# A change to a kernel

A Trainium2 kernel in raw Bass. Each change is traced through the code before it is run; then its result is given, and at the end why.

## The inputs

From the reference program:

~~~python
kernel_name = 'mk_prb_d2_jaxref_r8_96c548'
~~~

The reference program's inputs, by name, type and shape:

~~~text
L0_attn_x: float32 [4, 256, 256]
L0_attn_A_log: float32 [256, 16]
L0_attn_D: float32 [256]
L0_attn_W_x: float32 [96, 256]
L0_attn_W_dt: float32 [256, 64]
L0_attn_b_dt: float32 [256]
L0_ffn_W1: float32 [1024, 256]
L0_ffn_W2: float32 [256, 1024]
L0_ffn_W3: float32 [1024, 256]
L1_attn_c_attn_w: float32 [256, 768]
L1_attn_c_attn_b: float32 [768]
L1_attn_c_proj_w: float32 [256, 256]
L1_attn_c_proj_b: float32 [256]
L1_attn_cam_gate: float32 [128]
L1_attn_cam_w0: float32 [1]
L1_attn_cam_w1: float32 [1]
L1_ffn_W1: float32 [8, 256, 512]
L1_ffn_b1: float32 [8, 512]
L1_ffn_W2: float32 [8, 512, 512]
L1_ffn_b2: float32 [8, 512]
L1_ffn_W3: float32 [8, 512, 256]
L1_ffn_b3: float32 [8, 256]
L1_ffn_Wg: float32 [256, 8]
L1_ffn_bg: float32 [8]
~~~

## The kernel

This version passes the check below. Parts that the changes do not touch are left out, as marked.

~~~python
from contextlib import ExitStack
import concourse.bass as bass
from concourse import mybir
F32 = mybir.dt.float32
BF16 = mybir.dt.bfloat16
I32 = mybir.dt.int32
U32 = mybir.dt.uint32
ALU = mybir.AluOpType
ACT = mybir.ActivationFunctionType
AX = mybir.AxisListType
P = 128
BATCH, SEQ, D = 4, 256, 256
TOK = BATCH * SEQ
NT = TOK // P
DH = D // P
NS, RANK = 16, 64
H0 = 1024
HC = H0 // P
QT_ = 4
QW = TOK // QT_
UNITS = NS * DH
UPQ = UNITS // QT_
NE, HM = 8, 512
KM = HM // P
MT = 2 * NT + NE - 1
BANK_OF_QK = (0, 1, 2, 3, 4, 5, 0, 1)
EPS = 1e-5
SCALE = 0.25
V_BDT, V_D, V_ALOG, V_QKB, V_GATE, V_W0, V_W1, V_B1, V_B2, V_WG, V_END = (
# ... lines 30 to 33 left out
def build(nc, x, wx, wdt, w1, w3, w2, vecs, rows, consts, bconsts, sel, cattn, cproj,
          mw1, mw2, mw3, b3, zeros, home_of, no_home, out):
    assert UPQ == HC and UNITS == QT_ * UPQ
    with ExitStack() as ctx:
        def sb(name, shape, dt=F32):
            return ctx.enter_context(nc.sbuf_tensor(name, shape, dt))
        def sem(name):
            return ctx.enter_context(nc.semaphore(name))
# ... lines 42 to 49 left out
        loan2 = moe_w2[:, 6:8].rearrange("p e k n -> p (e k n)")
        ffn_out = loan2[:, 0:2048].rearrange("p (k t) -> p k t", k=DH)
# ... lines 52 to 57 left out
        nrmT = sb("nrmT", [P, DH, TOK])
        area_c = sb("area_c", [P, 2048])
        nrm = area_c[:].rearrange("p (t d) -> p t d", t=NT)
        yacc = area_c[:].rearrange("p (k t) -> p k t", k=DH)
        area_d = sb("area_d", [P, 2048])
        delta = area_d[:].rearrange("p (k t) -> p k t", k=DH)
        qT = area_d[:].rearrange("p (k t) -> p k t", k=DH)
        area_e = sb("area_e", [P, 2048])
        du = area_e[:].rearrange("p (k t) -> p k t", k=DH)
        kT = area_e[:].rearrange("p (k t) -> p k t", k=DH)
        area_f = sb("area_f", [P, 2048])
        decay = area_f[:].rearrange("p (i t) -> p i t", i=2)
        val = area_f[:].rearrange("p (t d) -> p t d", t=NT)
        area_g = sb("area_g", [P, 2048])
        state = area_g[:].rearrange("p (i t) -> p i t", i=2)
        ctxT = area_g[:].rearrange("p (k t) -> p k t", k=DH)
        area_h = sb("area_h", [P, 2048])
        bc_split = area_h[:, 0:512].bitcast(BF16)
        wx_sb = area_h[:, 512:832].rearrange("p (k m) -> p k m", k=DH)
        wdt_sb = area_h[0:RANK, 832:1088]
        cattn_sb = sb("cattn_sb", [P, DH, 3 * D + NE])
        cproj_sb = sb("cproj_sb", [P, DH, D])
        vec = sb("vec", [P, V_END])
# ... lines 81 to 88 left out
        ln_v = sb("ln_v", [P, NT])
        ln_s = sb("ln_s", [P, NT])
        ln_r = sb("ln_r", [P, NT])
        ln_t = sb("ln_t", [P, NT])
        gw = [area_g[:, 64 * i:64 * i + 64].rearrange("p (t e) -> p t e", e=NE) for i in range(8)]
        logit, expd, first, second, keyed, comb, place, tmp64 = gw
        hits = area_g[:, 512:512 + MT * NE].rearrange("p (m e) -> p m e", e=NE)
        g8 = [area_g[:, 768 + 8 * i:776 + 8 * i] for i in range(10)]
        top, esum, keymax, top2, e2, ones8, tiles8, upto8, base8, slotf = g8
        tile_int = area_g[:, 860:868].bitcast(I32)
        owner_f = area_g[:, 872:872 + MT]
# ... lines 100 to 105 stand in the diff
        b3_sb = cattn_sb[0:NE].rearrange("p k n -> p (k n)")[:, TOK:TOK + D]
        probs = area_h[:].rearrange("p (b i t) -> p b i t", b=BATCH, i=2)
        probsT = nrmT[:].rearrange("p k t -> p (k t)").rearrange("p (b k t) -> p b k t", b=BATCH, k=2)
        smax = sb("smax", [P, 2, BATCH, 2])
# ... lines 110 to 116 stand in the diff
        raw2 = area_d[:, 1024:1536]
        yout = area_d[:, 1536:1792]
        h1T = area_e[:, 0:512].rearrange("p (k t) -> p k t", k=KM)
        h2T = area_e[:, 512:1024].rearrange("p (k t) -> p k t", k=KM)
# ... lines 121 to 127 stand in the diff
            return psum[:, i:i + n, :].rearrange("p b n -> p (b n)")
        L = {n: sem(f"load_{n}") for n in ("x", "x2", "wx", "wdt", "w1", "w3", "w2", "vec", "row", "cst", "bcst", "sel",
                                           "cattn", "cproj", "zero", "mw1", "mw2", "mw1_late", "mw2_late", "mw3", "b3", "home", "no_home")}
        dve_chain, act_chain, pool_chain = sem("dve_chain"), sem("act_chain"), sem("pool_chain")
        out_done = sem("out_done")
        stats_done = sem("stats_done")
        var_ready, sqrt_ready, nrm_ready, nrmT_ready = (
            sem("var_ready"), sem("sqrt_ready"), sem("nrm_ready"), sem("nrmT_ready"))
        turned = sem("turned")
        fly_ready, had_ready, down_ready = sem("fly_ready"), sem("had_ready"), sem("down_ready")
        rank_ready, rank_copied, bc_ready, bc_done = sem("rank_ready"), sem("rank_copied"), sem("bc_ready"), sem("bc_done")
# ... lines 139 to 158 stand in the diff
            sem("scores_ready"), sem("bias_ready"), sem("exp_done"), sem("probs_ready"), sem("probsT_ready"),
            sem("probsT_done"))
        context_ready, tanh_done, query_done, ctx_done = (
            sem("context_ready"), sem("tanh_done"), sem("query_done"), sem("ctx_done"))
        x_loaded, x_turned, xT_ready, l1_ready, r1_ready, t1_ready, h1_ready = (
            sem("x_loaded"), sem("x_turned"), sem("xT_ready"), sem("l1_ready"), sem("r1_ready"), sem("t1_ready"),
            sem("h1_ready"))
        l2_ready, r2_ready, t2_ready, h2_ready, l3_ready, y_ready, y_stored = (
            sem("l2_ready"), sem("r2_ready"), sem("t2_ready"), sem("h2_ready"), sem("l3_ready"), sem("y_ready"),
            sem("y_stored"))
        picked_ready = [sem(f"picked_ready{g}") for g in range(NT // 2)]
        proj_ready, first_added, out_ready = sem("proj_ready"), sem("first_added"), sem("out_ready")
        block = ctx.enter_context(nc.Block())
        def attention_steps():
            return [[(s // 3, s % 3, b) for b in range(BATCH) for s in [d - b // 2] if 0 <= s < 6]
                    for d in range(BATCH // 2 + 5)]
        def nth(which, b):
            turns = sorted((3 * p + i // 2, i, p) for p in range(2) for i in range(BATCH))
            return turns.index((3 * which + b // 2, b, which)) + 1
        def n_of(q, c):
            return q * (UPQ // DH) + c // DH
        @block.sync
        def _(sp):
            x_t = x.rearrange("(t p) d -> p t d", p=P)
# ... lines 183 to 191 stand in the diff
            sp.dma_start(row[:], rows).then_inc(L["row"], 16)
            sp.dma_start(cattn_sb[:, :, 0:3 * D], cattn.rearrange("(k p) n -> p k n", p=P)).then_inc(L["cattn"], 16)
            sp.dma_start(cproj_sb[:], cproj.rearrange("(k p) n -> p k n", p=P)).then_inc(L["cproj"], 16)
            e1 = mw1.rearrange("e (k p) n -> p e k n", p=P)
            e2_ = mw2.rearrange("e (k p) n -> p e k n", p=P)
            e3 = mw3.rearrange("e (k p) n -> p e k n", p=P)
            sp.dma_start(xbuf, zeros).then_inc(L["zero"], 16)
            sp.dma_start(home_buf, no_home).then_inc(L["no_home"], 16)
            sp.dma_start(home_sb[:], home_of).then_inc(L["home"], 16)
# ... lines 201 to 203 left out
            sp.wait_ge(hid_used, UNITS + 2)
            sp.wait_ge(b_ready, UNITS)
            sp.wait_ge(c_ready, UNITS)
            for e in (6, 7):
# ... lines 208 to 237 stand in the diff
                sp.dma_start(picked[0][:, 2 * g:2 * g + 2, :], y_t[:, 0, 2 * g:2 * g + 2, :]).then_inc(picked_ready[g], 16)
            out_t = out.rearrange("(t p) d -> p t d", p=P)
            for g in range(NT // 2):
                sp.wait_ge(out_ready, 2 * g + 2)
# ... lines 242 to 244 left out
        def _(pool):
# ... lines 246 to 248 left out
            nc.gpsimd.memset(bc_split[96:128, :], 0.0).then_inc(hid_ready, 2)
            pool.wait_ge(hid_ready, 2)
# ... lines 251 to 253 left out
            for stage, half in enumerate((1, 2, 4)):
                a = src.rearrange("p (g two n) -> p g two n", two=2, n=half * D)
                o = dst.rearrange("p (g two n) -> p g two n", two=2, n=half * D)
                if stage:
                    pool.wait_ge(fly_ready, 2 * stage)
# ... lines 259 to 270 stand in the diff
                nc.gpsimd.tensor_tensor(g[:, 0:QW], g[:, 0:QW], g[:, QW:2 * QW], ALU.mult).then_inc(prod_done, 1)
# ... lines 272 to 335 stand in the diff
            act.wait_ge(decay_zero, 1)
            act.wait_ge(delta_ready, 1)
            def decays(q, c):
                act.wait_ge(scan_done, q * UPQ + c + 1)
                nc.scalar.activation(decay[:, c % 2, :].rearrange("p (b t) -> p b t", b=BATCH)[:, :, 1:SEQ],
                                     delta[:, c % 2, :].rearrange("p (b t) -> p b t", b=BATCH)[:, :, 1:SEQ],
                                     ACT.Exp, scale=amat[:, bass.ds((c % DH) * NS + n_of(q, c), 1)]).then_inc(decay_ready, 1)
            def unit(q, c, last_quarter):
                u = q * UPQ + c
                if not (last_quarter and c == UPQ - 1):
                    decays(*((q, c + 1) if c + 1 < UPQ else (q + 1, 0)))
                act.wait_ge(up_ready, u + 1)
                act.wait_ge(hid_ready, u + 1)
                nc.scalar.copy(gl[c % 2], bank(6)).then_inc(up_read, 1)
                nc.scalar.activation(th[c % 2], bank(6)[:, 0:QW], ACT.Tanh, scale=0.5).then_inc(up_read, 1)
                act.wait_ge(up_read, 2 * u + 4)
                nc.scalar.add(th[c % 2], th[c % 2], 1.0).then_inc(th_ready, 1)
            def quarter(q, last_quarter):
                for c in range(UPQ):
                    unit(q, c, last_quarter)
# ... lines 356 to 361 stand in the diff
            quarter(QT_ - 1, True)
            act.wait_ge(var_ready, 2)
            nc.scalar.activation(ln_s[:], ln_v[:], ACT.Sqrt).then_inc(sqrt_ready, 1)
            for g in (0, 2):
                act.wait_ge(turned, 4 + g + 1)
                nc.scalar.copy(nrmT[:, g // 2, 0:512], bank(g)).then_inc(nrmT_ready, 1)
            def qk_out(g):
# ... lines 369 to 371 left out
                nc.scalar.activation(dst, bank(BANK_OF_QK[g]), ACT.Identity, bias=vec[:, V_QKB + m:V_QKB + m + 1]).then_inc(qk_done, 1)
            act.wait_ge(soft_in, 1)
            nc.scalar.activation(expd, logit, ACT.Exp).then_inc(soft_out, 1)
# ... lines 375 to 377 left out
            nc.scalar.activation(e2, top2, ACT.Exp).then_inc(e2_ready, 1)
# ... lines 379 to 382 left out
            nc.scalar.copy(combT, bank(4, 2)[0:NE, :]).then_inc(combT_done, 1)
            for steps in attention_steps():
                for which, step, b in steps:
                    a_bank, b_bank = (2 * b, 2 * b + 1) if which == 0 else (2 * b + 1, 2 * b)
                    if step == 0:
                        act.wait_ge(bias_ready, nth(which, b))
                        for i in range(2):
                            nc.scalar.activation(probs[:, b, i, :], bank(a_bank)[:, SEQ * i:SEQ * i + SEQ], ACT.Exp,
                                                 bias=smax[:, which, b, i:i + 1], scale=SCALE,
                                                 accum_out=ssum[:, which, b, i:i + 1]).then_inc(exp_done, 1)
                    if step == 1:
                        act.wait_ge(probsT_ready, nth(which, b))
                        nc.scalar.copy(probsT[:, b].rearrange("p k t -> p (k t)"), bank(b_bank)).then_inc(probsT_done, 1)
                    if step == 2 and which == 0:
                        act.wait_ge(context_ready, nth(0, b))
                        nc.scalar.activation(probs[:, b, 0, :], bank(a_bank)[:, 0:SEQ], ACT.Tanh,
                                             scale=vec[:, V_GATE:V_GATE + 1]).then_inc(tanh_done, 1)
                    if step == 2 and which == 1:
                        act.wait_ge(context_ready, nth(1, b))
                        act.wait_ge(slots_ready, 2)
# ... lines 403 to 405 left out
            def gelus(src, dst, bias_col, e, done):
                for k in range(KM):
                    last = nc.scalar.activation(dst[:, k, :], bank(src)[:, P * k:P * k + P], ACT.Gelu,
                                                bias=vec[:, bass.ds(bias_col + KM * e + k, 1)])
# ... lines 410 to 431 left out
            act.wait_ge(y_stored, 16 * MT)
# ... lines 433 to 435 left out
        def _(pe):
            pe.wait_ge(L["cst"], 16)
            def turn_tiles(phase):
                for g in range(4):
                    k, th4 = g // 2, g % 2
                    for j in range(4):
                        t = 4 * th4 + j
                        if k == 0:
                            pe.wait_ge(nrm_ready, phase * NT + t + 1)
                        last = nc.tensor.transpose(bank(g)[:, P * j:P * j + P], nrm[:, t, P * k:P * k + P], ident)
                    last.then_inc(turned, 1)
# ... lines 447 to 459 stand in the diff
                for t in range(2):
# ... lines 461 to 469 stand in the diff
                    last = nc.tensor.matmul(bank(b + t), sel_w[:, bass.ds(which * NS + n, 1), :].rearrange("p s m -> p (s m)"),
                                            bc_split[:, 512 * t:512 * t + 512], start=True, stop=True)
                return last
            def up(q, c):
                for i, w in enumerate((gate_w, lin_w)):
                    for k in range(DH):
                        last = nc.tensor.matmul(bank(6)[:, QW * i:QW * i + QW], w[:, k, P * c:P * c + P],
                                                nrmT[:, k, bass.ds(q * QW, QW)], start=(k == 0), stop=(k == DH - 1))
# ... lines 478 to 481 left out
            pe.wait_ge(hid_ready, 2)
            pe.wait_ge(bc_done, 5)
            pe.wait_ge(z_read, 4)
# ... lines 485 to 493 left out
            def unit(q, c, last_quarter):
                u = q * UPQ + c
                left = UPQ - 1 - c if last_quarter else UPQ
                if left >= 2:
                    q2, c2 = ahead(q, c, 2)
                    pe.wait_ge(scan_done, u + 3)
                    select(2 * (c2 % 2), 0, n_of(q2, c2)).then_inc(b_ready, 1)
                pe.wait_ge(hid_ready, u + 3)
                if c == 0:
                    pe.wait_ge(acc_free, q + 1)
                for k in range(DH):
                    last = nc.tensor.matmul(bank(7)[:, QW * k:QW * k + QW], down_w[:, D * c + P * k:D * c + P * k + P], hid[c % 2],
                                            start=(c == 0 and k == 0), stop=(c == UPQ - 1), skip_group_check=True)
                last.then_inc(hid_used, 1)
                if left >= 1:
                    q1, c1 = ahead(q, c, 1)
                    pe.wait_ge(yc_done, u + 1)
                    select(4, 1, n_of(q1, c1)).then_inc(c_ready, 1)
                if left >= 2:
                    pe.wait_ge(up_read, 2 * u + 6)
                    up(q2, c2).then_inc(up_ready, 1)
            with pe.Fori(0, QT_ - 1) as q:
                for c in range(UPQ):
                    unit(q, c, False)
# ... lines 518 to 524 stand in the diff
                if j % 2:
                    last.then_inc(back_ready, 1)
            pe.wait_ge(x1_ready, NT)
            turn_tiles(1)
            pe.wait_ge(nrmT_ready, 8)
            pe.wait_ge(L["cattn"], 16)
            pe.wait_ge(v_done, 1)
            for t in range(NT):
                for k in range(DH):
                    last = nc.tensor.matmul(bank(t)[:, 0:D + NE], nrmT[:, k, P * t:P * t + P],
                                            cattn_sb[:, k, 2 * D:3 * D + NE], start=(k == 0), stop=(k == DH - 1))
                last.then_inc(v_ready, 1)
            def qk(g):
                m, t = g // 2, g % 2
                pe.wait_ge(v_done, 1 + BANK_OF_QK[g] + 1)
# ... lines 540 to 550 left out
            pe.wait_ge(v_done, 1 + NT)
# ... lines 552 to 576 left out
            for steps in attention_steps():
                for which, step, b in steps:
                    a, o = (bank(2 * b), bank(2 * b + 1)) if which == 0 else (bank(2 * b + 1), bank(2 * b))
                    tokens = slice(SEQ * b, SEQ * b + SEQ)
                    if step == 0:
                        if which == 0 and b == 2:
                            pe.wait_ge(combT_done, 1)
                        if which == 0 and b == 3:
                            pe.wait_ge(slots_ready, 1)
# ... lines 586 to 625 left out
            def turn(src, dst, need, ready, m):
# ... lines 627 to 629 left out
                last.then_inc(ready, 1)
# ... lines 631 to 645 left out
            def loaded(*names):
                for n in names:
                    pe.wait_ge(L[n], 16 * {"mw1": 6, "mw2": 6, "mw1_late": 2, "mw3": NE, "mw2_late": 2}[n])
# ... lines 649 to 681 left out
        def _(dve):
            chain = [0]
            def link(ins):
                chain[0] += 1
                ins.then_inc(dve_chain, 1)
                dve.wait_ge(dve_chain, chain[0])
            def normalise(phase):
# ... lines 689 to 691 left out
                link(ins)
                nc.vector.tensor_scalar(ln_v[:], mv[:, :, 1], EPS, None, ALU.add).then_inc(var_ready, 1)
                dve.wait_ge(sqrt_ready, phase + 1)
                link(nc.vector.reciprocal(ln_r[:], ln_s[:]))
                link(nc.vector.tensor_tensor(ln_t[:], ln_r[:], ln_r[:], ALU.mult))
                link(nc.vector.tensor_tensor(ln_t[:], ln_t[:], ln_v[:], ALU.mult))
                link(nc.vector.tensor_scalar(ln_t[:], ln_t[:], -0.5, 1.5, ALU.mult, ALU.add))
                link(nc.vector.tensor_tensor(ln_r[:], ln_r[:], ln_t[:], ALU.mult))
# ... lines 700 to 712 stand in the diff
                if t == 4:
                    dve.wait_ge(L["x2"], 16)
                nc.vector.bn_stats(st6[:, t, :], res[:, t, :]).then_inc(stats_done, 1)
            normalise(0)
# ... lines 717 to 725 stand in the diff
            nc.vector.tensor_copy(bc_split[32:64, :], area_e[32:64, 0:TOK]).then_inc(bc_done, 1)
            nc.vector.tensor_copy(bc_split[64:96, :], area_e[64:96, 0:TOK]).then_inc(bc_done, 1)
# ... lines 728 to 752 stand in the diff
                b = bank(2 * (c % 2), 2)
                nc.vector.tensor_tensor(b, du[:, c % DH, :], b, ALU.mult).then_inc(bx_done, 1)
            nc.vector.memset(ln_t[:, 0:1], 0.0).then_inc(scan_done, 2)
            nc.vector.memset(ln_t[:, 1:2], 0.0).then_inc(hid_used, 2)
            nc.vector.memset(ln_t[:, 2:3], 0.0).then_inc(up_read, 2)
            nc.vector.memset(ln_t[:, 3:4], 0.0).then_inc(acc_free, 1)
            product(0, 0)
            def unit(q, c, last_quarter):
                u = q * UPQ + c
                dve.wait_ge(bx_done, u + 1)
                dve.wait_ge(decay_ready, u + 1)
                dve.wait_ge(y_added, u + 1)
                nc.vector.tensor_tensor_scan(state[:, c % 2, :], decay[:, c % 2, :], bank(2 * (c % 2), 2), 0.0,
                                             ALU.mult, ALU.add).then_inc(scan_done, 1)
                if not (last_quarter and c == UPQ - 1):
                    product(*((q, c + 1) if c + 1 < UPQ else (q + 1, 0)))
                dve.wait_ge(scan_done, u + 3)
                dve.wait_ge(c_ready, u + 1)
                nc.vector.tensor_tensor(state[:, c % 2, :], state[:, c % 2, :], bank(4, 2), ALU.mult).then_inc(yc_done, 1)
            with dve.Fori(0, QT_ - 1) as q:
                for c in range(UPQ):
# ... lines 774 to 779 stand in the diff
                    nc.vector.bn_stats(st6[:, t, :], res[:, t, :]).then_inc(stats_done, 1)
            for g in range(4):
                dve.wait_ge(back_ready, g + 1)
                nc.vector.tensor_tensor(res[:, 2 * g:2 * g + 2, :].rearrange("p t d -> p (t d)"),
                                        res[:, 2 * g:2 * g + 2, :].rearrange("p t d -> p (t d)"), bank(g), ALU.add).then_inc(x1_ready, 2)
# ... lines 785 to 788 left out
            for g in (1, 3):
                dve.wait_ge(turned, 4 + g + 1)
                nc.vector.tensor_copy(nrmT[:, g // 2, 512:1024], bank(g)).then_inc(nrmT_ready, 1)
# ... lines 792 to 795 left out
            for t in range(NT):
                dve.wait_ge(v_ready, t + 1)
                nc.vector.tensor_tensor(logit[:, t, :], bank(t)[:, D:D + NE], row[:, R_BG:R_BG + NE],
                                        ALU.add).then_inc(dve_chain, 1)
                chain[0] += 1
                nc.vector.tensor_tensor(val[:, t, :], bank(t)[:, 0:D], row[:, R_VB:R_VB + D], ALU.add).then_inc(v_done, 1)
            dve.wait_ge(dve_chain, chain[0])
# ... lines 803 to 817 left out
            nc.vector.tensor_tensor(mask[:], first, second, ALU.add).then_inc(mask_ready, 1)
# ... lines 819 to 824 left out
            nc.vector.tensor_tensor(comb, comb, tmp64, ALU.add).then_inc(comb_ready, 1)
# ... lines 826 to 836 left out
            for k, choice in enumerate((first, second)):
                link(nc.vector.tensor_tensor(tmp64, choice, place, ALU.mult))
                link(nc.vector.tensor_reduce(slotf, tmp64, AX.X, ALU.add))
                ins = nc.vector.tensor_copy(slot[:, k, :], slotf)
                if k == 0:
                    link(ins)
                else:
                    ins.then_inc(slots_ready, 1)
            link(nc.vector.tensor_tensor(hits, upto8.unsqueeze(1).to_broadcast([P, MT, NE]),
                                         cst[:, C_TILE:C_TILE + MT].unsqueeze(2).to_broadcast([P, MT, NE]), ALU.is_le))
            link(nc.vector.tensor_reduce(owner_f, hits, AX.X, ALU.add))
# ... lines 848 to 853 stand in the diff
                    if step == 0:
                        src = bank(2 * b + which).rearrange("p (i t) -> p i t", i=2)
                        dve.wait_ge(scores_ready, nth(which, b))
                        link(nc.vector.tensor_reduce(smax[:, which, b, :], src, AX.X, ALU.max))
                        nc.vector.tensor_scalar(smax[:, which, b, :], smax[:, which, b, :], -SCALE, None,
                                                ALU.mult).then_inc(bias_ready, 1)
# ... lines 860 to 867 left out
                for which, step, b in steps:
                    if step == 2 and which == 0:
                        dve.wait_ge(tanh_done, b + 1)
                        q0 = qT[:, 0, SEQ * b:SEQ * b + SEQ]
                        nc.vector.scalar_tensor_tensor(q0, probs[:, b, 0, :], lw[:, 1:2], q0, ALU.mult, ALU.add).then_inc(query_done, 1)
            nc.vector.memset(ln_t[:, 5:6], 0.0).then_inc(y_ready, 1)
            def x_out(m, first_tile):
# ... lines 875 to 877 left out
                nc.vector.tensor_copy(xT.rearrange("p k t -> p (k t)"), bank(0)[:, 0:D]).then_inc(xT_ready, 1)
            def raw_out(dst, src, product, used, done, m, first_tile):
                dve.wait_ge(product, m + 1)
                if not first_tile:
                    dve.wait_ge(used, m)
# ... lines 883 to 889 stand in the diff
                if not first_tile:
                    y_out(m - 1)
                if left >= 2:
                    raw_out(raw1, 1, l1_ready, t1_ready, r1_ready, m + 2, False)
                if left >= 3:
                    x_out(m + 3, False)
            def add_projection(b):
                dve.wait_ge(proj_ready, b + 1)
                both = res[:, 2 * b:2 * b + 2, :].rearrange("p t d -> p (t d)")
                nc.vector.tensor_tensor(both, both, bank(2 * b), ALU.add).then_inc(proj_added, 1)
# ... lines 900 to 915 left out
            dve.wait_ge(proj_added, BATCH)
            for g in range(NT // 2):
                dve.wait_ge(picked_ready[g], 32)
                for k in range(2):
                    if k:
                        dve.wait_ge(first_added, 2 * g + 2)
                    for t in (2 * g, 2 * g + 1):
                        nc.vector.scalar_tensor_tensor(res[:, t, :], picked[k][:, t, :], gain[:, k, t:t + 1], res[:, t, :],
                                                       ALU.mult, ALU.add).then_inc((first_added, out_ready)[k], 1)
def _layouts(v):
# ... lines 926 to 929 left out
    cols = lambda a: a.reshape(-1, P).T
    attn_b = f("L1_attn_c_attn_b")
    one = lambda n: np.broadcast_to(f(n).reshape(1, 1), (P, 1))
    vecs = np.concatenate([
# ... lines 934 to 946 left out
    sel = np.zeros((P, 2 * NS, P), np.uint16)
# ... lines 948 to 950 left out
    return {
        "x": f("L0_attn_x").reshape(TOK, D), "wx": np.concatenate([wx[:RANK].T, bc, bc, bc], axis=1),
        "wdt": f("L0_attn_W_dt").T, "w1": f("L0_ffn_W1").T, "w3": f("L0_ffn_W3").T, "w2": f("L0_ffn_W2").T,
        "vecs": vecs, "rows": np.broadcast_to(rows[None], (P, R_END)), "consts": consts, "bconsts": bconsts,
        "sel": sel.reshape(P, -1), "cattn": f("L1_attn_c_attn_w"), "cproj": f("L1_attn_c_proj_w"),
# ... lines 956 to 962 stand in the diff
    import concourse.bacc as bacc
    from concourse.bass_utils import run_bass_kernel_spmd
    nc = bacc.Bacc("TRN2", target_bir_lowering=False, num_devices=1)
    arrays = {f"in_{n}": np.ascontiguousarray(a) for n, a in _layouts(inputs).items()}
    args = [nc.dram_tensor(n, a.shape, mybir.dt.from_np(a.dtype), kind="ExternalInput").ap() for n, a in arrays.items()]
    result = nc.dram_tensor("out_0", (TOK, D), F32, kind="ExternalOutput").ap()
    build(nc, *args, result)
    got = run_bass_kernel_spmd(nc, [arrays], core_ids=[0]).results[0]["out_0"]
    return got.reshape(BATCH, SEQ, D)
~~~

## The check

Each version is built for the chip and then run in the instruction-level simulator with its race detector on. The run must end, and the outputs must be finite and agree with the reference within bounds. A version can fail by a data race, a semaphore race, a deadlock, NaN or inf, wrong values, a read of memory that it has not written, or a refusal by the build. The simulator fills memory that was never written with NaN and refuses most reads of bytes that still belong to an earlier tile.

## Change 1, to the kernel above

~~~diff
--- before.py
+++ after.py
@@ -100,6 +100,7 @@
         mask = sb("mask", [P, NT, NE], BF16)
         gain = sb("gain", [P, 2, NT])
         slot = sb("slot", [P, 2, NT], U32)
+        home_slot = sb("home_slot", [P, 2, NT], U32)
         owner = sb("owner", [P, MT], I32)
         lw = sb("lw", [P, 2])
         combT = cattn_sb[0:NE].rearrange("p k n -> p (k n)")[:, 0:TOK]
@@ -110,7 +111,9 @@
         ssum = sb("ssum", [P, 2, BATCH, 2])
         sinv = sb("sinv", [P, 2, BATCH, 2])
         home_sb = sb("home_sb", [P, 2 * NT], I32)
+        homes = sb("homes_sb", [P, MT], I32)
         home = sb("home", [P, 1], I32)
+        home_seen = sb("home_seen", [P, 1], I32)
         xin = sb("xin", [P, D])[:]
         xT = sb("xT", [P, D])[:].rearrange("p (k t) -> p k t", k=DH)
         raw1 = area_d[:, 512:1024]
@@ -121,7 +124,7 @@
         picked = [area_c[:].rearrange("p (t d) -> p t d", t=NT),
                   nrmT[:].rearrange("p k t -> p (k t)").rearrange("p (t d) -> p t d", t=NT)]
         xbuf = nc.dram_tensor("dispatched", (MT * P, D), F32, kind="Internal").ap()
-        home_buf = nc.dram_tensor("homes", (MT * P, 1), I32, kind="Internal").ap()
+        home_buf = nc.dram_tensor("homes", (P * MT, 1), I32, kind="Internal").ap()
         ybuf = nc.dram_tensor("expert_rows", (2 * TOK + MT * P, D), F32, kind="Internal").ap()
         psum = ctx.enter_context(nc.psum_tensor("psum", [P, 8, 512], F32))
         def bank(i, n=1):
@@ -139,20 +142,20 @@
         z_ready, absexp_done, onepl_done, log_done, amat_ready, delta_ready, z_read = (
             sem("z_ready"), sem("absexp_done"), sem("onepl_done"), sem("log_done"), sem("amat_ready"),
             sem("delta_ready"), sem("z_read"))
-        decay_zero, yinit_done = sem("decay_zero"), sem("yinit_done")
+        decay_zero, less_lost = sem("decay_zero"), sem("less_lost")
         b_ready, c_ready, decay_ready = sem("b_ready"), sem("c_ready"), sem("decay_ready")
         bx_done, scan_done, yc_done, y_added = sem("bx_done"), sem("scan_done"), sem("yc_done"), sem("y_added")
         up_ready, up_read, th_ready, prod_done, hid_ready, hid_used, acc_free = (
             sem("up_ready"), sem("up_read"), sem("th_ready"), sem("prod_done"), sem("hid_ready"), sem("hid_used"),
             sem("acc_free"))
-        sumT_ready, back_ready, x1_ready = sem("sumT_ready"), sem("back_ready"), sem("x1_ready")
+        sumT_ready, late_sumT_ready, back_ready, x1_ready = sem("sumT_ready"), sem("late_sumT_ready"), sem("back_ready"), sem("x1_ready")
         z2_ready, lw_ready = sem("z2_ready"), sem("lw_ready")
         logits_ready, soft_in, soft_out, top2_ready, e2_ready, mask_ready, prefix_ready, slots_ready = (
             sem("logits_ready"), sem("soft_in"), sem("soft_out"), sem("top2_ready"), sem("e2_ready"),
             sem("mask_ready"), sem("prefix_ready"), sem("slots_ready"))
         owner_ready, comb_ready, combT_ready, combT_done = (
             sem("owner_ready"), sem("comb_ready"), sem("combT_ready"), sem("combT_done"))
-        scattered, homes_scattered, home_loaded = sem("scattered"), sem("homes_scattered"), sem("home_loaded")
+        scattered, homes_scattered, homes_loaded, home_ready = sem("scattered"), sem("homes_scattered"), sem("homes_loaded"), sem("home_ready")
         bias_added, proj_added = sem("bias_added"), sem("proj_added")
         qk_ready, qk_done, v_ready, v_done = sem("qk_ready"), sem("qk_done"), sem("v_ready"), sem("v_done")
         scores_ready, bias_ready, exp_done, probs_ready, probsT_ready, probsT_done = (
@@ -183,9 +186,9 @@
             sp.dma_start(res[:, 0:4, :], x_t[:, 0:4, :]).then_inc(L["x"], 16)
             sp.dma_start(res[:, 4:8, :], x_t[:, 4:8, :]).then_inc(L["x2"], 16)
             sp.dma_start(cst[:], consts).then_inc(L["cst"], 16)
+            sp.dma_start(vec[:], vecs).then_inc(L["vec"], 16)
             sp.dma_start(wx_sb, wx.rearrange("(k p) m -> p k m", p=P)).then_inc(L["wx"], 16)
             sp.dma_start(wdt_sb, wdt).then_inc(L["wdt"], 16)
-            sp.dma_start(vec[:], vecs).then_inc(L["vec"], 16)
             sp.dma_start(gate_w, w1.rearrange("(k p) h -> p k h", p=P)).then_inc(L["w1"], 16)
             sp.dma_start(lin_w, w3.rearrange("(k p) h -> p k h", p=P)).then_inc(L["w3"], 16)
             sp.dma_start(bcst[:], bconsts.bitcast(BF16)).then_inc(L["bcst"], 16)
@@ -208,30 +211,24 @@
                 sp.dma_start(moe_w1[:, e], e1[:, e]).then_inc(L["mw1_late"], 16)
             for e in range(NE):
                 sp.dma_start(moe_w3[:, e], e3[:, e]).then_inc(L["mw3"], 16)
-            sp.wait_ge(sumT_ready, 4)
+            sp.wait_ge(sumT_ready, 2)
+            sp.wait_ge(late_sumT_ready, 2)
             for e in (6, 7):
                 sp.dma_start(moe_w2[:, e], e2_[:, e]).then_inc(L["mw2_late"], 16)
             sp.wait_ge(qk_ready, 8)
             sp.dma_start(b3_sb, b3).then_inc(L["b3"], 16)
             def load_x(m):
                 sp.dma_start(xin, xbuf[bass.ds(m * P, P), :]).then_inc(x_loaded, 16)
-            def load_home(m):
-                sp.dma_start(home[:], home_buf[bass.ds(m * P, P), :]).then_inc(home_loaded, 16)
             sp.wait_ge(scattered, 16 * 2 * NT)
             load_x(0)
             for m in (1, 2, 3):
                 sp.wait_ge(x_turned, m)
                 load_x(m)
             sp.wait_ge(homes_scattered, 16 * 2 * NT)
-            load_home(0)
+            sp.dma_start(homes[:], home_buf.rearrange("(p m) one -> p (m one)", p=P)).then_inc(homes_loaded, 16)
             with sp.Fori(1, MT - 3) as m:
                 sp.wait_ge(x_turned, m + 3)
                 load_x(m + 3)
-                sp.wait_ge(y_stored, 16 * m)
-                load_home(m)
-            for m in range(MT - 3, MT):
-                sp.wait_ge(y_stored, 16 * m)
-                load_home(m)
             y_t = ybuf[0:2 * TOK].rearrange("(k t p) d -> p k t d", k=2, p=P)
             sp.wait_ge(y_stored, 16 * MT)
             for g in range(NT // 2):
@@ -259,12 +256,20 @@
                 nc.gpsimd.tensor_tensor(o[:, :, 0, :], a[:, :, 0, :], a[:, :, 1, :], ALU.add).then_inc(fly_ready, 1)
                 nc.gpsimd.tensor_tensor(o[:, :, 1, :], a[:, :, 0, :], a[:, :, 1, :], ALU.subtract).then_inc(fly_ready, 1)
                 src, dst = dst, src
+            for k in range(DH):
+                pool.wait_ge(z_read, 2 * k + 2)
+                pool.wait_ge(onepl_done, k + 1)
+                nc.gpsimd.tensor_tensor(delta[:, k, :], delta[:, k, :], area_g[:, TOK * k:TOK * k + TOK],
+                                        ALU.subtract).then_inc(less_lost, 1)
             pool.wait_ge(nrmT_ready, 4)
             pool.wait_ge(L["vec"], 16)
             for k in range(DH):
                 nc.gpsimd.tensor_scalar(yacc[:, k, :], nrmT[:, k, :], vec[:, V_D + k:V_D + k + 1], None,
                                         ALU.mult).then_inc(y_added, 1)
-            def unit(q, c):
+            def add_state(c):
+                nc.gpsimd.tensor_tensor(yacc[:, c % 2, :], yacc[:, c % 2, :], state[:, c % 2, :],
+                                        ALU.add).then_inc(y_added, 1)
+            def unit(q, c, late=False, last=False):
                 u = q * UPQ + c
                 g = gl[c % 2]
                 pool.wait_ge(th_ready, u + 1)
@@ -272,64 +277,83 @@
                 pool.wait_ge(prod_done, u + 1)
                 pool.wait_ge(hid_used, u + 1)
                 nc.gpsimd.tensor_tensor(hid[c % 2], g[:, 0:QW], th[c % 2], ALU.mult).then_inc(hid_ready, 1)
-                pool.wait_ge(yc_done, u + 1)
-                pool.wait_ge(y_added, u + 1)
-                nc.gpsimd.tensor_tensor(yacc[:, c % 2, :], yacc[:, c % 2, :], state[:, c % 2, :],
-                                        ALU.add).then_inc(y_added, 1)
-            with pool.Fori(0, QT_) as q:
+                if late:
+                    return
+                n = u - last
+                pool.wait_ge(yc_done, n + 1)
+                pool.wait_ge(y_added, n + 1)
+                add_state(c - last)
+            with pool.Fori(0, QT_ - 1) as q:
                 for c in range(UPQ):
                     unit(q, c)
+            for c in range(UPQ):
+                unit(QT_ - 1, c, late=(c == UPQ - 2), last=(c == UPQ - 1))
             pool.wait_ge(acc_free, QT_ + 1)
             pool.wait_ge(y_added, UNITS + 2)
-            for g in range(4):
+            for g in (2, 3):
                 t = slice(g * QW, g * QW + QW)
-                nc.gpsimd.tensor_tensor(yacc[:, :, t], yacc[:, :, t], ffn_out[:, :, t], ALU.add).then_inc(sumT_ready, 1)
+                nc.gpsimd.tensor_tensor(yacc[:, :, t], yacc[:, :, t], ffn_out[:, :, t], ALU.add).then_inc(late_sumT_ready, 1)
             pool.wait_ge(nrm_ready, 2 * NT)
             pool.wait_ge(L["row"], 16)
             nc.gpsimd.tensor_tensor(res[:], res[:], row[:, R_PB:R_PB + D].unsqueeze(1).to_broadcast([P, NT, D]),
                                     ALU.add).then_inc(bias_added, 1)
-            def slots_of(k, t):
-                return bass.IndirectOffsetOnAxis(ap=slot[:, k, t:t + 1], axis=0)
+            def at(slots, k, t):
+                return bass.IndirectOffsetOnAxis(ap=slots[:, k, t:t + 1], axis=0)
             pool.wait_ge(L["zero"], 16)
             pool.wait_ge(slots_ready, 1)
             for t in range(NT):
                 for k in range(2):
-                    pool.indirect_dma_start(out=xbuf, out_offset=slots_of(k, t), in_=nrm[:, t, :],
+                    pool.indirect_dma_start(out=xbuf, out_offset=at(slot, k, t), in_=nrm[:, t, :],
                                             in_offset=None).then_inc(scattered, 16)
+            pool.wait_ge(slots_ready, 2)
             pool.wait_ge(L["no_home"], 16)
             pool.wait_ge(L["home"], 16)
             for t in range(NT):
                 for k in range(2):
-                    pool.indirect_dma_start(out=home_buf, out_offset=slots_of(k, t), in_=home_sb[:, k * NT + t:k * NT + t + 1],
+                    pool.indirect_dma_start(out=home_buf, out_offset=at(home_slot, k, t),
+                                            in_=home_sb[:, k * NT + t:k * NT + t + 1],
                                             in_offset=None).then_inc(homes_scattered, 16)
-            with pool.Fori(0, MT) as m:
-                pool.wait_ge(home_loaded, 16 * m + 16)
+            def store_y(m):
+                nc.gpsimd.tensor_copy(home[:], homes[:, bass.ds(m, 1)]).then_inc(home_ready, 1)
+                pool.wait_ge(home_ready, m + 1)
                 pool.wait_ge(y_ready, m + 2)
+                nc.gpsimd.tensor_tensor(home_seen[:], home[:], home[:], ALU.add)
                 pool.indirect_dma_start(out=ybuf, out_offset=bass.IndirectOffsetOnAxis(ap=home[:, 0:1], axis=0),
                                         in_=yout, in_offset=None).then_inc(y_stored, 16)
+            pool.wait_ge(homes_loaded, 16)
+            store_y(0)
+            with pool.Fori(1, MT) as m:
+                pool.wait_ge(y_stored, 16 * m)
+                store_y(m)
         @block.scalar
         def _(act):
+            act.wait_ge(var_ready, 1)
+            nc.scalar.activation(ln_s[:], ln_v[:], ACT.Sqrt).then_inc(sqrt_ready, 1)
             act.wait_ge(L["vec"], 16)
             nc.scalar.activation(amat[:], vec[:, V_ALOG:V_ALOG + 2 * NS], ACT.Exp).then_inc(act_chain, 1)
             act.wait_ge(act_chain, 1)
             nc.scalar.mul(amat[:], amat[:], -1.0).then_inc(amat_ready, 1)
-            act.wait_ge(z2_ready, 1)
-            nc.scalar.activation(lw[:, 1:2], lw[:, 0:1], ACT.Tanh, scale=0.5).then_inc(lw_ready, 1)
-            act.wait_ge(var_ready, 1)
-            nc.scalar.activation(ln_s[:], ln_v[:], ACT.Sqrt).then_inc(sqrt_ready, 1)
             for g in (0, 2):
                 act.wait_ge(turned, g + 1)
                 nc.scalar.copy(nrmT[:, g // 2, 0:512], bank(g)).then_inc(nrmT_ready, 1)
             act.wait_ge(rank_ready, 1)
             nc.scalar.copy(area_f[0:RANK, 0:TOK], bank(0, 2)[0:RANK, :]).then_inc(rank_copied, 1)
             for k in range(DH):
+                z, e = bank(2 + 2 * k, 2), area_g[:, TOK * k:TOK * k + TOK]
                 act.wait_ge(z_ready, k + 1)
-                nc.scalar.activation(area_g[:, TOK * k:TOK * k + TOK], bank(2 + 2 * k, 2), ACT.Abs,
-                                     bias=vec[:, V_BDT + k:V_BDT + k + 1]).then_inc(z_read, 1)
-            act.wait_ge(z_read, 2)
-            nc.scalar.activation(area_g[:], area_g[:], ACT.Exp, scale=-1.0).then_inc(absexp_done, 1)
-            act.wait_ge(onepl_done, 1)
-            nc.scalar.activation(loan2[:, 0:2048], loan2[:, 0:2048], ACT.Ln).then_inc(log_done, 1)
+                nc.scalar.activation(e, z, ACT.Abs, bias=vec[:, V_BDT + k:V_BDT + k + 1]).then_inc(z_read, 1)
+                act.wait_ge(z_read, 2 * k + 1)
+                nc.scalar.activation(e, e, ACT.Exp, scale=-1.0).then_inc(absexp_done, 1)
+                nc.scalar.activation(delta[:, k, :], z, ACT.Relu, bias=vec[:, V_BDT + k:V_BDT + k + 1]).then_inc(z_read, 1)
+            act.wait_ge(bc_ready, 1)
+            act.wait_ge(hid_ready, 2)
+            nc.scalar.copy(bc_split[0:96, :], bank(6, 2)[0:96, :]).then_inc(bc_done, 1)
+            for k in range(DH):
+                act.wait_ge(onepl_done, k + 1)
+                nc.scalar.activation(loan2[:, TOK * k:TOK * k + TOK], loan2[:, TOK * k:TOK * k + TOK],
+                                     ACT.Ln).then_inc(log_done, 1)
+            act.wait_ge(z2_ready, 1)
+            nc.scalar.activation(lw[:, 1:2], lw[:, 0:1], ACT.Tanh, scale=0.5).then_inc(lw_ready, 1)
             for g, b in enumerate((0, 1, 6, 7)):
                 act.wait_ge(had_ready, g + 1)
                 nc.scalar.mul(down_w[:, 512 * g:512 * g + 512], bank(b), 0.5 / H0 ** 0.5).then_inc(down_ready, 1)
@@ -356,6 +380,7 @@
                 act.wait_ge(hid_used, q * UPQ + UPQ + 2)
                 nc.scalar.copy(ffn_out[:, :, bass.ds(q * QW, QW)],
                                bank(7).rearrange("p (k t) -> p k t", k=DH)).then_inc(acc_free, 1)
+            act.wait_ge(amat_ready, 1)
             decays(0, 0)
             with act.Fori(0, QT_ - 1) as q:
                 quarter(q, False)
@@ -447,13 +472,14 @@
             turn_tiles(0)
             pe.wait_ge(nrmT_ready, 4)
             pe.wait_ge(L["wx"], 16)
-            for cols, b, ready in ((slice(0, RANK), 0, rank_ready), (slice(RANK, RANK + 96), 6, bc_ready)):
+            def project_norm(cols, b, ready):
                 m = cols.stop - cols.start
                 for t in range(2):
                     for k in range(DH):
                         last = nc.tensor.matmul(bank(b + t)[0:m, :], wx_sb[:, k, cols], nrmT[:, k, 512 * t:512 * t + 512],
                                                 start=(k == 0), stop=(k == DH - 1))
                 last.then_inc(ready, 1)
+            project_norm(slice(0, RANK), 0, rank_ready)
             pe.wait_ge(rank_copied, 1)
             pe.wait_ge(L["wdt"], 16)
             for k in range(DH):
@@ -461,9 +487,11 @@
                     last = nc.tensor.matmul(bank(2 + 2 * k + t), wdt_sb[:, P * k:P * k + P],
                                             area_f[0:RANK, 512 * t:512 * t + 512], start=True, stop=True)
                 last.then_inc(z_ready, 1)
+            project_norm(slice(RANK, RANK + 96), 6, bc_ready)
             pe.wait_ge(fly_ready, 6)
-            pe.wait_ge(bc_done, 2)
             for g, b in enumerate((0, 1, 6, 7)):
+                if g == 2:
+                    pe.wait_ge(bc_done, 2)
                 nc.tensor.matmul(bank(b), hadamard, fly[:, 512 * g:512 * g + 512], start=True, stop=True).then_inc(had_ready, 1)
             def select(b, which, n):
                 for t in range(2):
@@ -518,7 +546,7 @@
             for c in range(UPQ):
                 unit(QT_ - 1, c, True)
             for j in range(NT):
-                pe.wait_ge(sumT_ready, j // 2 + 1)
+                pe.wait_ge((sumT_ready, late_sumT_ready)[j // 4], j // 2 % 2 + 1)
                 for k in range(DH):
                     last = nc.tensor.transpose(bank(j // 2)[:, D * (j % 2) + P * k:D * (j % 2) + P * k + P],
                                                yacc[:, k, P * j:P * j + P], ident)
@@ -700,13 +728,6 @@
                 for t in range(NT):
                     nc.vector.tensor_scalar(nrm[:, t, :], res[:, t, :], mv[:, t, 0:1], ln_r[:, t:t + 1],
                                             ALU.subtract, ALU.mult).then_inc(nrm_ready, 1)
-            dve.wait_ge(L["vec"], 16)
-            nc.vector.tensor_copy(cattn_sb[:, :, 3 * D:3 * D + NE],
-                                  vec[:, V_WG:V_WG + DH * NE].rearrange("p (k e) -> p k e", k=DH)).then_inc(v_done, 1)
-            nc.vector.scalar_tensor_tensor(lw[:, 0:1], vec[:, V_W1:V_W1 + 1], 0.5, vec[:, V_W0:V_W0 + 1],
-                                           ALU.mult, ALU.add).then_inc(z2_ready, 1)
-            dve.wait_ge(lw_ready, 1)
-            nc.vector.tensor_scalar(lw[:, 1:2], lw[:, 1:2], 0.5, 0.5, ALU.mult, ALU.add).then_inc(lw_ready, 1)
             for t in range(NT):
                 if t == 0:
                     dve.wait_ge(L["x"], 16)
@@ -717,9 +738,19 @@
             for g in (1, 3):
                 dve.wait_ge(turned, g + 1)
                 nc.vector.tensor_copy(nrmT[:, g // 2, 512:1024], bank(g)).then_inc(nrmT_ready, 1)
+            dve.wait_ge(L["vec"], 16)
+            nc.vector.tensor_copy(cattn_sb[:, :, 3 * D:3 * D + NE],
+                                  vec[:, V_WG:V_WG + DH * NE].rearrange("p (k e) -> p k e", k=DH)).then_inc(v_done, 1)
+            nc.vector.scalar_tensor_tensor(lw[:, 0:1], vec[:, V_W1:V_W1 + 1], 0.5, vec[:, V_W0:V_W0 + 1],
+                                           ALU.mult, ALU.add).then_inc(z2_ready, 1)
+            u1 = loan2[:, 0:2048].rearrange("p (k t) -> p k t", k=DH)
+            e = area_g[:].rearrange("p (k t) -> p k t", k=DH)
+            for k in range(DH):
+                dve.wait_ge(absexp_done, k + 1)
+                link(nc.vector.tensor_scalar(u1[:, k, :], e[:, k, :], 1.0, None, ALU.add))
+                nc.vector.scalar_tensor_tensor(e[:, k, :], u1[:, k, :], -1.0, e[:, k, :], ALU.add,
+                                               ALU.subtract).then_inc(onepl_done, 1)
             v = bank(6, 2)
-            dve.wait_ge(bc_ready, 1)
-            nc.vector.tensor_copy(bc_split[0:96, :], v[0:96, :]).then_inc(bc_done, 1)
             dve.wait_ge(bc_done, 1)
             nc.vector.tensor_tensor(area_e[0:96, 0:TOK], v[0:96, :], bc_split[0:96, :], ALU.subtract).then_inc(bc_done, 1)
             dve.wait_ge(bc_done, 2)
@@ -728,25 +759,17 @@
             dve.wait_ge(bc_done, 4)
             link(nc.vector.tensor_tensor(area_e[64:96, 0:TOK], area_e[64:96, 0:TOK], bc_split[64:96, :], ALU.subtract))
             nc.vector.tensor_copy(bc_split[64:96, :], area_e[64:96, 0:TOK]).then_inc(bc_done, 1)
-            dve.wait_ge(L["vec"], 16)
+            nc.vector.memset(decay.rearrange("p i (b t) -> p (i b) t", b=BATCH)[:, :, 0:1], 0.0).then_inc(decay_zero, 1)
+            dve.wait_ge(bc_done, 5)
+            dve.wait_ge(nrmT_ready, 4)
             for k in range(DH):
-                dve.wait_ge(z_ready, k + 1)
-                dve.wait_ge(z_read, 2)
-                nc.vector.tensor_scalar(delta[:, k, :], bank(2 + 2 * k, 2), vec[:, V_BDT + k:V_BDT + k + 1], 0.0,
-                                        ALU.add, ALU.max).then_inc(z_read, 1)
-            dve.wait_ge(absexp_done, 1)
-            u1, e = loan2[:, 0:2048], area_g
-            link(nc.vector.tensor_scalar(u1, e[:], 1.0, None, ALU.add))
-            nc.vector.scalar_tensor_tensor(e[:], u1, -1.0, e[:], ALU.add, ALU.subtract).then_inc(onepl_done, 1)
-            nc.vector.memset(decay.rearrange("p i (b t) -> p (i b) t", b=BATCH)[:, :, 0:1], 0.0).then_inc(decay_zero, 1)
-            dve.wait_ge(onepl_done, 1)
-            dve.wait_ge(z_read, 4)
-            link(nc.vector.tensor_tensor(area_d[:], area_d[:], e[:], ALU.subtract))
-            dve.wait_ge(log_done, 1)
-            nc.vector.tensor_tensor(area_d[:], area_d[:], u1, ALU.add).then_inc(delta_ready, 1)
-            dve.wait_ge(delta_ready, 1)
-            dve.wait_ge(nrmT_ready, 4)
-            link(nc.vector.tensor_tensor(area_e[:], area_d[:], nrmT[:].rearrange("p k t -> p (k t)"), ALU.mult))
+                dve.wait_ge(less_lost, k + 1)
+                dve.wait_ge(log_done, k + 1)
+                nc.vector.tensor_tensor(delta[:, k, :], delta[:, k, :], u1[:, k, :], ALU.add).then_inc(delta_ready, 1)
+                dve.wait_ge(delta_ready, k + 1)
+                link(nc.vector.tensor_tensor(du[:, k, :], delta[:, k, :], nrmT[:, k, :], ALU.mult))
+            dve.wait_ge(lw_ready, 1)
+            nc.vector.tensor_scalar(lw[:, 1:2], lw[:, 1:2], 0.5, 0.5, ALU.mult, ALU.add).then_inc(lw_ready, 1)
             def product(q, c):
                 u = q * UPQ + c
                 dve.wait_ge(b_ready, u + 1)
@@ -774,6 +797,14 @@
                     unit(q, c, False)
             for c in range(UPQ):
                 unit(QT_ - 1, c, True)
+            dve.wait_ge(yc_done, UNITS)
+            dve.wait_ge(y_added, UNITS)
+            nc.vector.tensor_tensor(yacc[:, 1, :], yacc[:, 1, :], state[:, 1, :], ALU.add).then_inc(y_added, 1)
+            dve.wait_ge(acc_free, QT_ + 1)
+            dve.wait_ge(y_added, UNITS + 2)
+            for g in (0, 1):
+                t = slice(g * QW, g * QW + QW)
+                nc.vector.tensor_tensor(yacc[:, :, t], yacc[:, :, t], ffn_out[:, :, t], ALU.add).then_inc(sumT_ready, 1)
             def statistics(g):
                 dve.wait_ge(x1_ready, 2 * g + 2)
                 for t in (2 * g, 2 * g + 1):
@@ -848,6 +879,12 @@
             link(nc.vector.tensor_scalar(owner_f, owner_f, float(NE - 1), None, ALU.min))
             nc.vector.tensor_copy(owner[:], owner_f).then_inc(owner_ready, 1)
             dve.wait_ge(owner_ready, 1)
+            row_of, tile_of = (area_g[:, 900 + 16 * i:916 + 16 * i].bitcast(U32).rearrange("p (k t) -> p k t", k=2)
+                               for i in range(2))
+            nc.vector.tensor_scalar(row_of, slot[:], P - 1, None, ALU.bitwise_and).then_inc(dve_chain, 1)
+            chain[0] += 1
+            link(nc.vector.tensor_scalar(tile_of, slot[:], 7, None, ALU.logical_shift_right))
+            link(nc.vector.scalar_tensor_tensor(home_slot[:], row_of, float(MT), tile_of, ALU.mult, ALU.add))
             nc.vector.memset(ln_t[:, 4:5], 0.0).then_inc(slots_ready, 1)
             for steps in attention_steps():
                 for which, step, b in steps:
@@ -883,7 +920,7 @@
                 nc.vector.tensor_copy(dst, bank(src)).then_inc(done, 1)
             def y_out(m):
                 dve.wait_ge(l3_ready, m + 1)
-                dve.wait_ge(home_loaded, 16 * m + 16)
+                dve.wait_ge(home_ready, m + 1)
                 nc.vector.tensor_copy(yout, bank(5)[:, 0:D]).then_inc(y_ready, 1)
             def expert_step(m, first_tile=False, left=MT):
                 raw_out(raw2, 3, l2_ready, t2_ready, r2_ready, m, first_tile)
@@ -956,7 +993,7 @@
         "mw1": f("L1_ffn_W1"), "mw2": f("L1_ffn_W2"), "mw3": f("L1_ffn_W3"), "b3": f("L1_ffn_b3"),
         "zeros": np.zeros((MT * P, D), np.float32),
         "home_of": (np.arange(2 * NT)[None] * P + np.arange(P)[:, None]).astype(np.int32),
-        "no_home": np.arange(2 * TOK, 2 * TOK + MT * P, dtype=np.int32)[:, None],
+        "no_home": np.arange(2 * TOK, 2 * TOK + MT * P, dtype=np.int32).reshape(MT, P).T.reshape(P * MT, 1),
     }
 def kernel(**inputs):
     import numpy as np
~~~

### Trace

1. Hunks in order.
 - New tiles `home_slot`, `homes`, `home_seen`; DRAM `home_buf` relaid as (P*MT, 1).
 - Semaphores: `yinit_done`, `home_loaded` go; `less_lost`, `late_sumT_ready`, `homes_loaded`, `home_ready` come.
 - SP: `vec` loads earlier; waits for both sum semaphores; one `homes` load replaces the per-tile ones.
 - Pool: subtracts into `delta`; last quarter skips one state add; sums only g 2, 3; scatters by `home_slot`; `store_y`.
 - ACT: Sqrt first; per-k Abs/Exp/Relu; copies bc banks 6-7; per-k Ln; tanh later; `amat_ready` wait.
 - PE: z before the bc projection; `bc_done` wait only from g == 2; split sum waits.
 - DVE: vec work moved; per-k u1/e and delta; last state add; sums g 0, 1; `home_slot` arithmetic; `y_out` waits `home_ready`.
 - Host: `no_home` transposed.

2. Prologue PSUM. PE writes rank to banks 0-1, waits `rank_copied`, writes z to 2-5, then bc to 6-7. Hadamard g 0, 1 reuse banks 0-1, already read by ACT. For banks 6-7, `if g == 2: pe.wait_ge(bc_done, 2)`: the first increment is ACT's copy, the second is DVE's subtraction reading `v`. Both readers have finished. ACT and DVE do not read 6-7 together, since DVE waits `bc_done` 1.

3. `z_read` counts. ACT now makes all four: Abs 1, Relu 2, Abs 3, Relu 4. `act.wait_ge(z_read, 2 * k + 1)` gives 1 and 3, ordering Abs before Exp in place. Pool's `2 * k + 2` gives 2 and 4, so Relu into `delta[:, k]` has landed. PE's existing wait for 4 still covers both z reads.

4. Softplus chain. DVE waits `absexp_done` k+1, links u1 = e + 1, then overwrites e with (u1-1)-e and raises `onepl_done`. Pool subtracts e, ACT takes Ln of u1, both after `onepl_done` k+1. DVE adds after `less_lost` and `log_done`. The result is relu - (u1-1-e) + ln(u1), the same as before.

5. Is `bc_split` written safely by ACT? The Pool memset covers partitions 96-128 and ACT covers 0-96; ACT also waits `hid_ready` 2. DVE's later increments run 2, 3, 4, 5. Does `du` overwrite `area_e` while the last bc copy reads it? `dve.wait_ge(bc_done, 5)` precedes it.

6. The removed `z_ready` waits in DVE protected `area_f`: the `decay_zero` memset overwrites columns that PE reads as the z moving operand. DVE now holds `absexp_done` 2 before that memset, and ACT raises the second only after `z_ready` 2. That read is over.

7. `delta_ready` now totals 2 but ACT still waits for 1. Does `decays(0, 1)` read `delta[:, 1]` early? It waits `scan_done` 2, and even `decays(0, 0)` waits 1; both come from DVE's memset with `then_inc(scan_done, 2)`, placed after `dve.wait_ge(delta_ready, k + 1)` with k = 1. Covered transitively. The scan's writes to `area_g` also follow DVE's `less_lost` 2 wait.

8. Deadlock in the prologue? Pool does fly first, needing only loads and its own counts, then waits on ACT and DVE. ACT's bc copy needs PE, which needs no Pool work until after bc. ACT's Ln needs `onepl_done`, which DVE raises before it waits `bc_done` 1. Tanh needs `z2_ready`, raised before that too. DVE's `lw_ready` wait comes after delta, and ACT reaches tanh right after Ln. No cycle. Moving `v_done`'s first increment keeps its count at 1.

9. Last quarter. Two init adds plus units 0..29 give `y_added` 32. Pool unit 30 returns after `hid`; unit 31 writes `hid`, then n = 31 - True = 30, waits `yc_done` 31 and `y_added` 31, and adds state half 0. DVE's scan of u = 31 needs 32, reached by unit 29. DVE then waits `yc_done` 32 and `y_added` 32 and adds half 1, whose previous add was unit 29. The two final adds touch different halves. Their increments may come in either order, but the only later waits are for 34, which needs both. In the loop `u - last` subtracts False, numerically zero.

10. Sums. Pool takes g 2, 3 and DVE g 0, 1, each after `acc_free` 5 and `y_added` 34. PE j 0..3 waits `sumT_ready` 1, 1, 2, 2; j 4..7 waits `late_sumT_ready` likewise. One engine feeds each count, so neither wait is ambiguous. SP reloads the loaned `moe_w2` weights only after both reach 2.

11. `home_slot`. MT = 23. slot & 127 is the row, slot >> 7 the tile, and row*23 + tile is at most 127*23+22 = 2920, which is exact in the fp32 internal arithmetic the Trainium skill describes for VectorE; its raw-bit mode makes the and/shift exact. `row_of` and `tile_of` lie in columns 900-931, past `owner_f` at 872-894. Both count in `dve_chain` before the combine. The `slot[:, 1]` write, raised on `slots_ready`, is followed by several linked operations and `owner_ready` before it is read back. The memset raising `slots_ready` 2 follows the linked `home_slot`, so Pool's wait for 2 covers it, and ACT's context writes over `area_g` wait 2 as well.

12. Layout. `no_home` at [p, m] is 2*TOK + m*128 + p, matching p*23+m and the load `(p m) one -> p (m one)`. Pool waited `no_home` before scattering; SP waits 256 increments before loading. All rows are written.

13. `store_y`. m = 0: copy to `home`, wait `home_ready` 1, `y_ready` 2 (memset plus `y_out(0)`), DMA. m = 1: wait `y_stored` 16 first, so `home` and `yout` are free; DVE's `y_out(1)` waits `home_ready` 2, which carries that fact. m = 22 waits 352; SP's final wait is 368. DVE does not need `y_stored` before `home_ready` 1, so no cycle.

14. `home_seen` raises nothing. Could its read of `home` meet the next copy's write? GpSimd is a strict FIFO per Q7 core according to the Trainium skill, and each core touches only its own 16 partitions, so the same core reads before it writes. Successive `home_seen` writes also have the next `home_ready` wait between them. Nothing reads the tile. SBUF growth is about 160 bytes; the total is not printed.

15. SP's x loop: m = 1..19 loads tiles 4..22, guarded by `x_turned` m+3, independent of storing. It was ordered the same way for xin before.

16. Forecast: no fault followed from the printed lines. The riskiest new access is the last state add split between Pool and DVE, closed by `dve.wait_ge(y_added, UNITS)` and the joint wait for UNITS + 2; the unsignalled `home_seen` and the hidden fly buffers leave some doubt. A pass is expected.

Verdict before the run: it passes the check (chance of passing: 83 in 100).

### Result

The version failed with a data race.

~~~text
RaceCondition: Single-core race (core 0)
WRITE(home) without proper synchronization with prior op READ(home) which is Pool instruction #150, but this WRITE is only synchronized with Pool instructions through #149.
Prior Instruction I-426 :  PL TensorTensor wait:S[y_ready]>=2 out=[dt.int32@home_seen_set:[[1, 128], [1, 1]]] in=[dt.int32@home_set:[[1, 128], [1, 1]], dt.int32@home_set:[[1, 128], [1, 1]]] op=AluOpType.add 
Current Instruction I-438 :  PL TensorCopy out=[dt.int32@home_set:[[1, 128], [1, 1]]] in=[dt.int32@homes_sb_set:R[Pool_tmp_441][[23, 128], [1, 1]]]  update:S[home_ready]++1
~~~

## Trying a fix

The message pairs Pool instruction #150, the `tensor_tensor` reading `home` behind `y_ready` >= 2 in `store_y(0)`, with I-438, the `tensor_copy` overwriting `home` inside the loop. The read raises no semaphore. `home_ready` 1 covers only the preceding copy, likely #149. The copy for m = 1 waits for `y_stored` 16, but that counts the DMA, issued after the read without waiting for it to complete. Step 14 relied on Pool queue order, which the check does not accept as synchronisation. The change's unsignalled `home_seen` line set this off. The read needs a completion increment waited for before the next copy. Waiting before the DMA covers every iteration, and the successive writes of `home_seen` too. A separate count leaves DVE's `home_ready` waits alone. No other unsignalled access shows in the change's printed lines.

~~~diff
--- before.py
+++ after.py
@@ -157,4 +157,5 @@
             sem("owner_ready"), sem("comb_ready"), sem("combT_ready"), sem("combT_done"))
         scattered, homes_scattered, homes_loaded, home_ready = sem("scattered"), sem("homes_scattered"), sem("homes_loaded"), sem("home_ready")
+        home_read = sem("home_read")
         bias_added, proj_added = sem("bias_added"), sem("proj_added")
         qk_ready, qk_done, v_ready, v_done = sem("qk_ready"), sem("qk_done"), sem("v_ready"), sem("v_done")
@@ -318,5 +319,6 @@
                 pool.wait_ge(home_ready, m + 1)
                 pool.wait_ge(y_ready, m + 2)
-                nc.gpsimd.tensor_tensor(home_seen[:], home[:], home[:], ALU.add)
+                nc.gpsimd.tensor_tensor(home_seen[:], home[:], home[:], ALU.add).then_inc(home_read, 1)
+                pool.wait_ge(home_read, m + 1)
                 pool.indirect_dma_start(out=ybuf, out_offset=bass.IndirectOffsetOnAxis(ap=home[:, 0:1], axis=0),
                                         in_=yout, in_offset=None).then_inc(y_stored, 16)
~~~

Each `store_y` raises `home_read` once, so m + 1 names exactly the current read, and Pool cannot reach the next copy before that read completes. The increment comes from an instruction earlier in the same queue, so the wait adds no cycle. One semaphore is added; the total is not printed, but the 256 on the core, of which some are reserved, leave likely room. A later race around `home`, `yout` or the final gather could still have been hidden, yet their `y_stored` and `home_ready` waits cover them on the printed lines. Chance of passing: 90 in 100.

The patched version passed the check.

The run confirms that `home_read` closes the race and that the added wait does not deadlock; the patched version was not run on a chip. It adds more order than the overwrite needs: the indirect DMA's issue now waits for the read, an overlap given up. A wait before the next copy would do. "No other unsignalled access" is too broad: in `project_norm`, only `last` signals, covering its earlier matmuls.

## Why change 1 failed

The message points to the rule: Pool program order does not satisfy this race detector; a waited completion count or an explicit drain must cover an earlier Pool compute read before Pool overwrites its buffer. Before the change, `home` was reloaded by DMA after `y_stored`, and no Pool compute instruction read it.

A chip would likely not be harmed: each Q7 core reads and writes the same partitions, and the Trainium skill (GPSIMD Engine Reference) says a core starts its next instruction after finishing its share. On that reading the patch meets a demand of the check and mends no fault that a chip would show.

The trace in hindsight. Step 14 reached the exact pair and closed it wrongly: "the same core reads before it writes". That argument fits the chip, but the check includes a race detector. The printed code gave the hint: Pool waits on its own counts between dependent operations, as in `pool.wait_ge(prod_done, u + 1)`. Step 13 called `home` free after `y_stored`, counting the DMA and forgetting the second reader. Step 16's "no fault followed from the printed lines" falls with them: the read, the missing increment and the overwrite are all printed.

Step 14's remark on successive `home_seen` writes is not what failed: the copy that `home_ready` counts comes after the earlier add in Pool's order.

Step 11 miscounts: 127*23+22 is 2943, not 2920; still exact in fp32 and within P*MT = 2944.

To carry over. When a change adds a compute read of a buffer that the same Pool queue overwrites later, look for a semaphore raised by that read, or by a later compute instruction of that queue, and waited on before the overwrite; the completion count of a DMA issued without waiting for the read does not cover it for this race detector.
